# A change to a kernel

A Trainium2 kernel in raw Bass. Each change is traced through the code before it is run; then its result is given, and at the end why.

## The inputs

From the reference program:

~~~python
kernel_name = 'mk_xattn_ffn_d4_seqx_r4_09db22'
~~~

The reference program's inputs, by name, type and shape:

~~~text
x: float32 [4, 512, 256]
ctx_1024: float32 [4, 64, 256]
L0_xattn_Wq: float32 [256, 256]
L0_xattn_bq: float32 [256]
L0_xattn_Wkv: float32 [256, 512]
L0_xattn_bkv: float32 [512]
L0_xattn_Wo: float32 [256, 256]
L0_xattn_bo: float32 [256]
L0_ffn_router_w: float32 [256, 8]
L0_ffn_gate_proj: float32 [8, 256, 704]
L0_ffn_up_proj: float32 [8, 256, 704]
L0_ffn_down_proj: float32 [8, 704, 256]
L1_xattn_fm_w: float32 [16, 16]
L1_xattn_fm_b: float32 [16]
L1_xattn_fc_w: float32 [256, 512]
L1_xattn_fc_b: float32 [256]
L1_ffn_w_ln1: float32 [256]
L1_ffn_w_ln2: float32 [256]
L1_ffn_W_kvd: float32 [256, 64]
L1_ffn_W_qd: float32 [256, 64]
L1_ffn_W_ku: float32 [64, 128]
L1_ffn_W_qu: float32 [64, 128]
L1_ffn_W_vu: float32 [64, 256]
L1_ffn_W_ropeq: float32 [64, 128]
L1_ffn_W_ropek: float32 [256, 128]
L1_ffn_W_o: float32 [256, 256]
L1_ffn_Wg_s: float32 [256, 256]
L1_ffn_Wu_s: float32 [256, 256]
L1_ffn_Wd_s: float32 [256, 256]
L1_ffn_Wg_r: float32 [7, 256, 256]
L1_ffn_Wu_r: float32 [7, 256, 256]
L1_ffn_Wd_r: float32 [7, 256, 256]
L1_ffn_W_router: float32 [256, 7]
L1_ffn_routing_bias: float32 [7]
L2_ffn_w_gate: float32 [704, 256]
L2_ffn_w_up: float32 [704, 256]
L2_ffn_w_down: float32 [256, 704]
L3_xattn_w_q: float32 [256, 256]
L3_xattn_b_q: float32 [256]
L3_xattn_w_k: float32 [256, 256]
L3_xattn_b_k: float32 [256]
L3_xattn_w_v: float32 [256, 256]
L3_xattn_b_v: float32 [256]
L3_xattn_w_o: float32 [256, 256]
L3_xattn_b_o: float32 [256]
L3_ffn_Wg: float32 [256, 8]
L3_ffn_W1: float32 [8, 256, 512]
L3_ffn_W2: float32 [8, 256, 512]
L3_ffn_W3: float32 [8, 512, 256]
~~~

## The kernel

This version passes the check below. Parts that the changes do not touch are left out, as marked.

~~~python
from contextlib import ExitStack
import numpy as np
import concourse.bass as bass
from concourse import mybir
ALU = mybir.AluOpType
ACT = mybir.ActivationFunctionType
F32 = mybir.dt.float32
BF16 = mybir.dt.bfloat16
I32 = mybir.dt.int32
U32 = mybir.dt.uint32
AX_X = mybir.AxisListType.X
P = 128
B, S, D = 4, 512, 256
T = B * S // P
TB = S // P
KC = D // P
L = 64
H, HD = 16, 16
HC = H // KC
SCALE = HD ** -0.5
LAT = 64
HH = HD // 2
NE = 8
TOP = 2
LN_EPS, RMS_EPS, L2_EPS = 1e-5, 1e-5, 1e-12
ROUTED = (TOP * B * S + NE * (P - 1)) // P
SLOTS = ROUTED * P
# ... lines 28 to 30 left out
def _constants():
# ... lines 32 to 54 left out
    inv = np.float32(1.0) / np.float32(10000.0) ** (np.arange(0, HH, 2, dtype=np.float32) / np.float32(HH))
# ... lines 56 to 67 left out
class Semaphores:
# ... lines 69 to 75 left out
    def __call__(self, name):
        self.made.append(self.nc.alloc_semaphore(f"{self.tag}_{name}"))
        return self.made[-1]
def bcast(ap, axis, n):
    ap = ap.unsqueeze(axis)
    shape = list(ap.shape)
    shape[axis] = n
    return ap.broadcast_to(shape)
# ... lines 84 to 87 left out
def build(nc, ctx, ins, out):
    def sb(name, shape, dt=F32):
        return ctx.enter_context(nc.sbuf_tensor(name, shape, dt))
    consts = sb("consts", [P, ins["consts"].shape[1]])
    def const(k):
        return consts[:, CONST[k][0]:CONST[k][1]]
    ident, ones = const("ident"), const("ones")
    x = sb("x", [P, T, D])
    inner = sb("inner", [P, T, D])
    xn = sb("xn", [P, T, D])
    xnT = sb("xnT", [P, KC, T * P])
    ctx_tok = sb("ctx_tok", [L, B, D])
# ... lines 100 to 105 stand in the diff
    x_rows = nc.dram_tensor("x_rows", [B * S, D], F32, kind="Internal").ap()
    y_slots = nc.dram_tensor("y_slots", [SLOTS, D], F32, kind="Internal").ap()
    RING = 16
    pool_sem = lambda n: ctx.enter_context(nc.semaphore(n))
    weights_loaded = [ctx.enter_context(nc.semaphore(f"weights_loaded{n}")) for n in range(2)]
    rows_in = [pool_sem(f"rows_in{j}") for j in range(2)]
    rows_got = [pool_sem(f"rows_got{r}") for r in range(RING)]
# ... lines 113 to 117 left out
    loads = []
# ... lines 119 to 152 left out
    w.fc1, w.bo1 = matrix("L1_xattn_fc_wT", 2 * D, D), spread("L1_xattn_fc_b", D)
    w.ln1, w.ln2 = spread("L1_ffn_w_ln1", D), spread("L1_ffn_w_ln2", D)
    w.kvd, w.qd = matrix("L1_ffn_W_kvd", D, LAT), matrix("L1_ffn_W_qd", D, LAT)
# ... lines 156 to 164 left out
    w.fm = sb("fm_diag", [P, P])
    w.fmb = sb("fm_bias", [P, 1])
    w.fm_signs = sb("fm_signs", [P, 2, P])
    w.fmb_signs = sb("fm_bias_signs", [P, 1])
    w.fmb_row = sb("fm_bias_row", [P, HD])
    with ExitStack() as st:
        sem = Semaphores(nc, st, "p")
        loaded, made, tr_done, tr_copied, prep = (sem(n) for n in (
            "loaded", "made", "tr", "trc", "prep"))
        fm_rows = st.enter_context(nc.sbuf_tensor("fm_rows", [P, HD], F32))
        tp = st.enter_context(nc.psum_tensor("ctx_tp", [P, KC, B * L], F32))
        ctx_load = st.enter_context(nc.sbuf_tensor("ctx_load", [P, B * L // P, D], F32))
        with nc.Block() as block:
            FIRST = 7
            @block.sync
            def _(sp):
# ... lines 181 to 185 left out
                sp.dma_start(w.fmb_row[:], ins["L1_xattn_fm_b"].partition_broadcast(P)).then_inc(loaded, 16)
                sp.dma_start(fm_rows[:], ins["L1_xattn_fm_wT"]).then_inc(loaded, 16)
                sp.dma_start(w.fmb[:], ins["L1_xattn_fm_b8"]).then_inc(loaded, 16)
                for dst, src in loads[0:first_loads]:
                    sp.dma_start(dst, src).then_inc(weights_loaded[0], 16)
            @block.vector
            def _(dve):
# ... lines 193 to 198 stand in the diff
                nc.vector.tensor_copy(ones_h[:], ones).then_inc(prep, 1)
                dve.wait_ge(made, 1)
                for half, sign in ((slice(0, P // 2), 1.0), (slice(P // 2, P), -1.0)):
                    for u in range(2):
                        nc.vector.tensor_scalar(w.fm_signs[:, u, half], w.fm[:, u * P // 2:(u + 1) * P // 2], sign, None, ALU.mult)
                    nc.vector.tensor_scalar(w.fmb_signs[half, :], w.fmb[half, :], sign, None, ALU.mult).then_inc(prep, 1)
                dve.wait_ge(tr_done, 1)
                nc.vector.tensor_copy(ctxT[:].rearrange("p k b l -> p k (b l)"), tp[:]).then_inc(prep, 1)
                for k in range(KC):
                    nc.vector.tensor_copy(ctxT2[:, k], bcast(tp[:, k, :].rearrange("p (b l) -> p b l", b=B), 2, 2))\
                        .then_inc(prep, 1)
            @block.tensor
            def _(pe):
                pe.wait_ge(loaded, 16 * FIRST)
                for t in range(B * L // P):
                    for k in range(KC):
                        last = nc.tensor.transpose(tp[:, k, t * P:(t + 1) * P], ctx_load[:, t, k * P:(k + 1) * P], ident)
                last.then_inc(tr_done, 1)
    def stay_busy(to, count):
        columns = to.shape[-1] // P
        for _ in range(count):
            nc.tensor.matmul(to.rearrange("p (a c) -> p a c", c=P), ident_h[:], bcast(ones_h[:], 1, columns), start=True, stop=True)
    def normalise(tag, x, xn, rms_weight=None, router=None, stats=None, stats_of_xn=None, arriving=None, early=()):
        with ExitStack() as st:
            sem = Semaphores(nc, st, tag)
            tmp = lambda n, s: st.enter_context(nc.sbuf_tensor(f"{tag}_{n}", s, F32))
            stats_done, step, rooted, xn_ready, turned, copied = (sem(n) for n in (
                "stats", "step", "root", "xn", "turned", "copied"))
            st6 = tmp("st6", [P, T, 6]) if stats is None else stats
            mean, var, dif = tmp("mean", [P, T]), tmp("var", [P, T]), tmp("dif", [P, T])
            m2, root, rstd = tmp("m2", [P, T]), tmp("root", [P, T]), tmp("rstd", [P, T])
            tp = [st.enter_context(nc.psum_tensor(f"{tag}_tp{j}", [P, KC, P], F32)) for j in range(4)]
            idle = st.enter_context(nc.psum_tensor(f"{tag}_idle", [P, S], F32))
# ... lines 232 to 236 left out
            with nc.Block() as block:
                if arriving is not None or early:
                    @block.sync
                    def _(sp):
                        if arriving is not None:
                            sp.wait_ge(*arriving)
                        for dst, source, loaded in early:
                            sp.dma_start(dst, source).then_inc(loaded, 16)
# ... lines 245 to 290 left out
                def _(act):
                    act.preload_act_table(ACT.Sqrt)
                    act.wait_ge(step, 8 if rms_weight is None else 9)
                    nc.scalar.activation(root[:], var[:], ACT.Sqrt).then_inc(rooted, 1)
                    for t in range(T if stats_of_xn is None else 0):
                        act.wait_ge(turned, t + 1)
                        nc.scalar.copy(xnT[:, :, t * P:(t + 1) * P], tp[t % 4][:]).then_inc(copied, 1)
                @block.tensor
                def _(pe):
# ... lines 300 to 313 left out
                    for t in range(T if stats_of_xn is None else 0):
                        if t >= 4:
                            pe.wait_ge(copied, t - 3)
                        pe.wait_ge(xn_ready, t + 1)
                        for k in range(KC):
                            last = nc.tensor.transpose(tp[t % 4][:, k, :], xn[:, t, k * P:(k + 1) * P], ident)
                        last.then_inc(turned, 1)
                        if router is None:
                            stay_busy(idle[:, 0:2 * P], 1)
                        if router is not None and t % TB == 1 and t > TB:
                            logits(t // TB - 1)
                    if router is not None:
# ... lines 326 to 333 stand in the diff
        QC, HQ = KC * SG, HC // SG
# ... lines 335 to 457 stand in the diff
                        last.then_inc(sc_made, 1)
                    def turn_outputs(t, j):
                        pe.wait_ge(o_done, t + 1)
                        for c in range(OC):
                            last = nc.tensor.transpose(ob[j][:, c * P:(c + 1) * P],
                                                       ho[:].rearrange("p h d -> p (h d)")[:, c * P:(c + 1) * P], ident)
                        last.then_inc(ot_made, 1)
# ... lines 465 to 471 left out
                    def project(t):
                        pe.wait_ge(ot_done, t + 1)
                        if positive(t):
                            pe.wait_ge(added, t)
                        for c in range(OC):
                            last = nc.tensor.matmul(yb[:], hoT[:, c, :], wo[:, c, :], start=(c == 0), stop=(c == OC - 1))
                        last.then_inc(y_made, 1)
# ... lines 479 to 509 left out
                        body(i)
                    body(PAIR - 1, last_pair=True)
                    turn_outputs(T - 1, 1)
                    project(T - 1)
                @block.scalar
# ... lines 515 to 526 stand in the diff
                    def copy_outputs(t, j):
                        act.wait_ge(ot_made, t + 1)
                        nc.scalar.copy(hoT[:].rearrange("p c q -> p (c q)"), ob[j][:]).then_inc(ot_done, 1)
                    def copy_probs(t, j):
                        for half in range(2):
                            act.wait_ge(pt_made, t * 2 + half + 1)
                            nc.scalar.copy(pT[:, 4 * half:4 * half + 4, :].rearrange("p r q -> p (r q)"), sc[j][:, half, :])\
# ... lines 534 to 557 left out
                def _(dve):
                    def less_maximum(t, j):
# ... lines 560 to 563 left out
                        nc.vector.tensor_tensor(pr[j][:], s3, bcast(mx[:], 2, L), ALU.subtract).then_inc(less_done, 1)
                    def sums(t, j):
# ... lines 566 to 568 left out
                        nc.vector.reciprocal(rs[j][:], sm[:]).then_inc(rec_done, 1)
                    def divide(t, j):
                        dve.wait_ge(rec_done, t + 1)
                        dve.wait_ge(o_made, t + 1)
                        nc.vector.tensor_tensor(ho[:], ob[j][:].rearrange("p (h d) -> p h d", d=VD),
# ... lines 574 to 579 stand in the diff
                        nc.vector.bn_stats(st6[:, t, :], x[:, t, :])
                    def body(i, first=False, last_pair=False):
                        t = i * 2
                        if not first:
                            divide(t - 1, 1)
                            statistics(t - 2)
# ... lines 586 to 605 left out
    def cross_attention_turned(tag, wq, wk, wv, wo, bq, bk, bv, bo, loads=()):
# ... lines 607 to 609 left out
        U = UT * P
        UNITS = T // UT
        PER_B = S // U
        PAIRS = H // 2
        assert R == 2 * HD and P == 2 * L
        with ExitStack() as st:
            sem = Semaphores(nc, st, tag)
            tmp = lambda n, s: st.enter_context(nc.sbuf_tensor(f"{tag}_{n}", s, F32))
            ps = lambda n, s: st.enter_context(nc.psum_tensor(f"{tag}_{n}", s, F32))
            kd = tmp("kd", [P, B, KC, 2, L])
            vd = tmp("vd", [P, B, PAIRS, 2, HD])
# ... lines 621 to 624 left out
            qb, ob, rb = (ps(n, [P, KC, U]) for n in ("qb", "ob", "rb"))
            sum_to, spread_to = (const(n).rearrange("p (v c) -> p v c", c=2 * HD) for n in ("sumto", "spread"))
            yb = ps("yb", [P, UT, D])
            prep = st.enter_context(ExitStack())
            tmp_p = lambda n, s: prep.enter_context(nc.sbuf_tensor(f"{tag}_{n}", s, F32))
            kT, vt = tmp_p("kT", [P, KC, B, L]), tmp_p("vt", [P, B, H, HD])
            k_made, k_done, v_made, v_done = (sem(n) for n in ("kmade", "kdone", "vmade", "vdone"))
# ... lines 632 to 646 left out
                def _(pool):
                    nc.gpsimd.memset(nm_parts[:], 0.0)
                    nc.gpsimd.tensor_copy(pick[:].rearrange("p g (a l) -> p (g a) l", l=L), bcast(const("pick"), 2, L))
                    nc.gpsimd.tensor_tensor(x[:], x[:], bcast(bo[:], 1, T), ALU.add)
# ... lines 651 to 669 left out
            qT = tmp("qT", [P, 2, KC, U])
# ... lines 671 to 673 left out
            q_made, q_done, s_made, max_done, nm_turned, nm_copied, st_made, exp_done, o_made, o_copied, sums_made, rec_done, \
                rec_spread, o_done, y_made, added, nm_split, nm_step = (sem(n) for n in (
# ... lines 676 to 680 left out
                    def _(sp):
                        for dst, src in loads:
                            sp.dma_start(dst, src).then_inc(weights_loaded[1], 16)
                        sp.wait_ge(weights_loaded[1], 16 * len(loads))
# ... lines 685 to 841 left out
                    def invert(u):
                        dve.wait_ge(sums_made, u + 1)
                        nc.vector.reciprocal(rc[:], rb[:, 0, 0:P]).then_inc(rec_done, 1)
# ... lines 845 to 850 left out
                    def add(u):
                        dve.wait_ge(y_made, u + 1)
                        nc.vector.tensor_tensor(x[:, u * UT:(u + 1) * UT, :], yb[:], x[:, u * UT:(u + 1) * UT, :], ALU.add)\
                            .then_inc(added, 1)
                    def statistics(u):
                        dve.wait_ge(added, u + 1)
                        for t in range(u * UT, (u + 1) * UT):
                            nc.vector.bn_stats(st6[:, t, :], x[:, t, :])
# ... lines 859 to 874 left out
    def latent_attention(tag, x):
# ... lines 876 to 878 left out
        SIDE = 4
        GROUPS = B * H // SIDE
        SLOTS_HELD = 4
        assert len(Q_PARTS) * HD == P
        with ExitStack() as st:
# ... lines 884 to 899 left out
            qr, kr = (weights.enter_context(nc.sbuf_tensor(f"{tag}_{n}", s, F32)) for n, s in (
# ... lines 901 to 903 left out
                def _(dve):
                    half = HH * H // 2
                    for dst, src in ((qr[:], w.ropeq[:]), *((kr[:, k, :], w.ropek[:, k, :]) for k in range(KC))):
                        nc.vector.tensor_scalar(dst[:, 0:half], src[:, half:], -1.0, None, ALU.mult)
                        nc.vector.tensor_copy(dst[:, half:], src[:, 0:half])
            with ExitStack() as s2:
                sem2 = Semaphores(nc, s2, f"{tag}p")
                ps2 = lambda n, s: s2.enter_context(nc.psum_tensor(f"{tag}p_{n}", s, F32))
# ... lines 912 to 965 left out
                    def _(act):
                        with act.Fori(0, B) as b:
                            for n in range(2):
                                act.wait_ge(lat_made, b * 2 + n + 1)
                                nc.scalar.copy(lat[n][:], lp[n][0:LAT, :]).then_inc(lat_done, 1)
                            act.wait_ge(v_made, b + 1)
                            nc.scalar.copy(va[:, bass.ts(b, TB), :, :].rearrange("p t h d -> p t (h d)"), vp[:])\
                                .then_inc(v_done, 1)
# ... lines 974 to 1015 left out
                    def _(pool):
                        with pool.Fori(0, B) as b:
                            for n, (both, done) in enumerate(((sin_k, k_done), (sin_q, q_done))):
                                pool.wait_ge(both, b + 2)
                                pool.wait_ge(split_done[n], b * 2 + 1)
                                nc.gpsimd.tensor_tensor(whole[n], t1[n], t2[n], ALU.add).then_inc(done, 1)
# ... lines 1022 to 1042 left out
            TILE = P // SIDE
# ... lines 1044 to 1050 left out
            with ExitStack() as s2:
                sem2 = Semaphores(nc, s2, f"{tag}a")
                ps2 = lambda n, s: s2.enter_context(nc.psum_tensor(f"{tag}a_{n}", s, F32))
# ... lines 1054 to 1084 left out
                with nc.Block() as block:
# ... lines 1086 to 1121 left out
                        def invert(o):
                            dve.wait_ge(sums_in, (o + 1) * 16)
                            nc.vector.reciprocal(rc[:], sums[:]).then_inc(rec_done, 1)
# ... lines 1125 to 1129 left out
                        def add(t):
                            dve.wait_ge(out_made, t + 1)
                            nc.vector.tensor_tensor(x[:, t, :], bank[t % 3][:, 0:D], x[:, t, :], ALU.add).then_inc(added, 1)
                            if t:
                                statistics(t - 1)
                        def statistics(t):
                            dve.wait_ge(added, t + 1)
                            nc.vector.bn_stats(st6[:, t, :], x[:, t, :])
# ... lines 1138 to 1230 left out
                    def _(pe):
# ... lines 1232 to 1295 left out
                        def project(t):
                            if t < 3:
                                pe.wait_ge(max_done, HEADS * TB)
                            else:
                                pe.wait_ge(added, t - 2)
                            pe.wait_ge(y_made, (t // TB + 1) * KC)
                            for k in range(KC):
                                last = nc.tensor.matmul(bank[t % 3][:, 0:D], yT[:, k, t * P:(t + 1) * P], w.o1[:, k, :],
                                                        start=(k == 0), stop=(k == KC - 1))
                            last.then_inc(out_made, 1)
                        for k in range(TB):
                            values(GROUPS - 1, k)
# ... lines 1308 to 1314 stand in the diff
        assert NB % 2 == 1
        with ExitStack() as st:
            tmp = lambda n, s, dt=F32: st.enter_context(nc.sbuf_tensor(f"{tag}_{n}", s, dt))
            wt = [tmp(f"wt{k}", [P, T]) for k in range(TOP)]
            slot = [tmp(f"slot{k}", [P, T], U32) for k in range(TOP)]
            owner = tmp("owner", [P, ROUTED], I32)
# ... lines 1321 to 1323 left out
            if shared:
                NB = (TOP * B * S + E * (P - 1)) // P
                with ExitStack() as s2:
                    kept = s2.enter_context(nc.semaphore(f"{tag}_kept"))
# ... lines 1328 to 1332 left out
                    with ExitStack() as s3:
                        beside_route = SharedExpert(s3, f"{tag}s", *shared, F, into, fills, kept)
                        with ExitStack() as s4:
                            lp = s4.enter_context(nc.psum_tensor(f"{tag}_lp", [P, T, NE], F32))
                            normalise(f"{tag}n", x, xn, rms_weight, (lp, wr, E), st6, early=beside_route.weights)
                            route(tag, lp, E, wt, slot, owner, token, bias, x, outer, beside_route)
                    kept_blocks(tag, kept_gu, kept_d, (kept, 16 * len(fills[0] + fills[1])), F, NB, E, owner, token)
            else:
                with ExitStack() as s2:
                    lp = s2.enter_context(nc.psum_tensor(f"{tag}_lp", [P, T, NE], F32))
# ... lines 1343 to 1365 stand in the diff
                            if n >= RING:
                                pool.wait_ge(used, n - RING + 1)
                            pool.indirect_dma_start(got[:, n % RING, :], None, y_slots[0:NB * P, :], bass.IndirectOffsetOnAxis(
                                ap=slot[n % TOP][:, n // TOP:n // TOP + 1], axis=0)).then_inc(rows_got[n % RING], 16)
                    @block.sync
                    def _(sp):
                        if result is not None:
                            tiles = result.rearrange("b (t p) d -> p (b t) d", p=P)
                            STORES = ((0, 4), (4, 8), (8, 12), (12, 14), (14, 15), (15, 16))
                            for lo, hi in STORES:
                                sp.wait_ge(used, hi * TOP)
                                sp.dma_start(tiles[:, lo:hi, :], into[:, lo:hi, :]).then_inc(stored, 16)
                            sp.wait_ge(stored, 16 * len(STORES))
                    @block.vector
                    def _(dve):
                        for n in range(T * TOP):
                            t, k = n // TOP, n % TOP
                            dve.wait_ge(rows_got[n % RING], 16 * (layer * T * TOP // RING + n // RING + 1))
                            if n:
                                dve.wait_ge(used, n)
                            nc.vector.scalar_tensor_tensor(into[:, t, :], got[:, n % RING, :], wt[k][:, t:t + 1], into[:, t, :],
                                                           ALU.mult, ALU.add).then_inc(used, 1)
# ... lines 1388 to 1392 left out
    class SharedExpert:
        def __init__(self, st, tag, w_gate, w_up, w_down, F, into, fills, kept):
            self.FC, self.into, self.fills, self.kept, self.tag = F // P, into, fills, kept, tag
            FC = self.FC
            sem = Semaphores(nc, st, tag)
# ... lines 1398 to 1405 left out
        def banks(self, st):
            ps = lambda n, s: st.enter_context(nc.psum_tensor(f"{self.tag}_{n}", s, F32))
            self.gp, self.up, self.yp = ps("gp", [P, self.FC, S]), ps("up", [P, self.FC, S]), [ps(f"yp{j}", [P, 2, D]) for j in range(2)]
# ... lines 1409 to 1450 left out
        def add(self, dve, b):
            for g in range(2):
                dve.wait_ge(self.y_made, b * 2 + g + 1)
                tiles = slice(b * TB + g * 2, b * TB + g * 2 + 2)
                nc.vector.tensor_tensor(self.into[:, tiles, :], self.yp[g][:], self.into[:, tiles, :], ALU.add).then_inc(self.added, 1)
    def route(tag, lp, E, wt, slot, owner, token, bias, x, outer, beside=None, rows=None):
        NB = ROUTED
        with ExitStack() as st:
            sem = Semaphores(nc, st, f"{tag}r")
            tmp = lambda n, s, dt=F32: st.enter_context(nc.sbuf_tensor(f"{tag}r_{n}", s, dt))
            ps = lambda n, s: st.enter_context(nc.psum_tensor(f"{tag}r_{n}", s, F32))
# ... lines 1462 to 1466 left out
            cnt, over, nb, part, first = tmp("cnt", [P, NE]), tmp("over", [P, NE, T]), tmp("nb", [P, NE]), \
# ... lines 1468 to 1480 left out
            if beside is None:
                idle = ps("idle", [P, S])
# ... lines 1483 to 1667 left out
    def blocks(tag, w_gate, w_up, w_down, F, NB, experts_n, owner, token, rounds=None):
# ... lines 1669 to 1875 left out
                def _(sp):
                    for n in range(NB):
                        sp.wait_ge(y_copied, n + 1)
                        sp.dma_start(y_slots.rearrange("(n p) d -> n p d", p=P)[n], yb[n % 2][:]).then_inc(rows_out[n % 2], 16)
                    sp.wait_ge(rows_out[0], 16 * (before[0] + (NB + 1) // 2))
                    sp.wait_ge(rows_out[1], 16 * (before[1] + NB // 2))
                @block.gpsimd
                def _(pool):
                    for n in range(NB):
                        if n >= 2:
                            pool.wait_ge(x_turned, n - 1)
                        nc.gpsimd.tensor_copy(index[n % 2][:], token[:, n:n + 1]).then_inc(index_ready, 1)
                        pool.wait_ge(index_ready, n + 1)
                        nc.gpsimd.tensor_tensor(spare[:], const("place"), const("place"), ALU.add)
                        pool.indirect_dma_start(xb[n % 2][:], None, x_rows, bass.IndirectOffsetOnAxis(ap=index[n % 2][:], axis=0))\
                            .then_inc(rows_in[n % 2], 16)
# ... lines 1892 to 2001 left out
            idle = ps("idle", [P, S])
# ... lines 2003 to 2041 left out
                    def add(b):
                        for n in range(2):
                            g = b * 2 + n
                            dve.wait_ge(picked, g + 1)
                            nc.vector.tensor_tensor(x[:, g * 2:g * 2 + 2, :], yp[g % 2][:], x[:, g * 2:g * 2 + 2, :],
                                                    ALU.add).then_inc(added, 1)
# ... lines 2048 to 2109 left out
        for dst, src, n, (am, sc, rc, a, mg), result, before in jobs:
# ... lines 2111 to 2114 left out
        for am, sc, rc, a, mg, src, dst, result, before in parts:
            nc.vector.tensor_reduce(am, src, AX_X, ALU.max, apply_absolute_value=True).then_inc(done, 1)
        for j, (am, sc, rc, a, mg, src, dst, result, before) in enumerate(parts):
            after(j, 1)
            nc.vector.tensor_scalar(rc, am, SIXTH_UP, 1e-12, ALU.mult, ALU.max).then_inc(done, 1)
        for am, sc, rc, a, mg, src, dst, result, before in parts:
# ... lines 2121 to 2123 left out
        for j, (am, sc, rc, a, mg, src, dst, result, before) in enumerate(parts):
            after(j, 2)
            nc.vector.reciprocal(rc, rc).then_inc(done, 1)
        for j, (am, sc, rc, a, mg, src, dst, result, before) in enumerate(parts):
            after(j, 4)
            nc.vector.tensor_tensor(v3(a), src, bcast(rc, 2, FP4_BLOCK), ALU.mult).then_inc(done, 1)
        for j, (am, sc, rc, a, mg, src, dst, result, before) in enumerate(parts):
            after(j, 5)
            nc.vector.tensor_scalar(mg.bitcast(U32), a.bitcast(U32), EXPONENT, None, ALU.bitwise_and).then_inc(done, 1)
        for j, (am, sc, rc, a, mg, src, dst, result, before) in enumerate(parts):
            after(j, 6)
            nc.vector.tensor_scalar(mg, mg, 1.0, HALVES_OF_ONE, ALU.max, ALU.mult).then_inc(done, 1)
        for j, (am, sc, rc, a, mg, src, dst, result, before) in enumerate(parts):
            after(j, 7)
            nc.vector.tensor_tensor(a, a, mg, ALU.add).then_inc(done, 1)
        for j, (am, sc, rc, a, mg, src, dst, result, before) in enumerate(parts):
            after(j, 8)
            nc.vector.tensor_tensor(a, a, mg, ALU.subtract).then_inc(done, 1)
        for j, (am, sc, rc, a, mg, src, dst, result, before) in enumerate(parts):
# ... lines 2143 to 2146 left out
        dst, src, n, (am, sc, rc, a, mg), result, before = job
# ... lines 2148 to 2200 left out
        def banks(self, st):
            self.tp = [st.enter_context(nc.psum_tensor(f"{self.tag}_tp{k}", [P, 512], F32)) for k in range(2)]
# ... lines 2203 to 2220 left out
        def copy(self, act):
            for n, (m, parts, dst) in enumerate(self.jobs):
                act.wait_ge(self.turned, n + 1)
                nc.scalar.copy(dst, self.tp[n % 2][0:dst.shape[0], 0:dst.shape[1]]).then_inc(self.copied, 1)
    def fp4_feed_forward(tag, F, weights):
# ... lines 2226 to 2228 left out
        with ExitStack() as st:
# ... lines 2230 to 2247 left out
            with nc.Block() as block:
# ... lines 2249 to 2273 left out
                    def add(n):
                        dve.wait_ge(y_made, n + 2)
                        nc.vector.tensor_tensor(x[:, n, :], yp[:], x[:, n, :], ALU.add).then_inc(added, 1)
# ... lines 2277 to 2327 left out
                def _(pe):
# ... lines 2329 to 2361 left out
                    pe.sem_inc(added, 1)
                    pe.sem_inc(y_made, 1)
# ... lines 2364 to 2377 left out
                    turn_hidden(T - 1)
                    down(T - 2)
                    down(T - 1)
    fp4_weights = Fp4Weights("f2w", 704)
    stages = [
        lambda: (normalise("n0", x, xn, arriving=(weights_loaded[0], 16 * first_loads)),
# ... lines 2384 to 2391 stand in the diff
                         bias=w.rbias, outer=x),
        lambda: (normalise("n5", x, xn, stats=st6), nearest_context("c2")),
        lambda: (normalise("n6", x, xn), fp4_feed_forward("f2", 704, fp4_weights)),
        lambda: (normalise("n7", x, xn), cross_attention_turned("a3", w.q3, w.k3, w.v3, w.o3, w.bq3, w.bk3, w.bv3, w.bo3)),
        lambda: experts("e3", 2, x, w.router[2], ins["L3_ffn_W1"], ins["L3_ffn_W2"], ins["L3_ffn_W3"], 512,
                        result=out),
# ... lines 2398 to 2432 left out
~~~

## The check

Each version is built for the chip and then run in the instruction-level simulator with its race detector on. The run must end, and the outputs must be finite and agree with the reference within bounds. A version can fail by a data race, a semaphore race, a deadlock, NaN or inf, wrong values, a read of memory that it has not written, or a refusal by the build. The simulator fills memory that was never written with NaN and refuses most reads of bytes that still belong to an earlier tile. The race detector takes semaphore waits and drains, with what follows from them, as order. Queue order serves between TensorE's matmuls and transposes, except in the row-tile case below; on another engine it does not order a compute instruction's write after an earlier compute instruction's read, whatever the distance. It also counts as data races, when nothing orders them, two engines on one PSUM bank and 32-partition quadrant, reads included; two matmuls from different row tiles of one tiling mode into one bank and quadrant; and two Pool instructions in which different Q7 cores both read or both write the same 16 partitions, the cores being counted from each operand's start partition. A wait on an engine's compute instruction covers its earlier compute instructions. Most reads of SBUF or PSUM bytes last written under another tensor's name are refused, padding included.

## Change 1, to the kernel above

~~~diff
--- before.py
+++ after.py
@@ -100,6 +100,7 @@
     ctxT = sb("ctxT", [P, KC, B, L])
     ctxT2 = sb("ctxT2", [P, KC, B, 2, L])
     st6 = sb("stats", [P, T, 6])
+    eps = sb("eps", [P, 1])
     ident_h = sb("ident_h", [P, P], BF16)
     causal_h = sb("causal_h", [P, P], BF16)
     before_h, ones_h = sb("before_h", [P, P], BF16), sb("ones_h", [P, P], BF16)
@@ -193,6 +194,7 @@
                 dve.wait_ge(loaded, 16 * FIRST)
                 nc.vector.tensor_tensor(w.fm[:].rearrange("p (h d) -> p h d", d=HD), bcast(fm_rows[:], 1, HC),
                                         bcast(const("head8"), 2, HD), ALU.mult).then_inc(made, 1)
+                nc.vector.memset(eps[:], LN_EPS)
                 nc.vector.tensor_copy(ident_h[:], ident).then_inc(prep, 1)
                 nc.vector.tensor_copy(causal_h[:], const("causal")).then_inc(prep, 1)
                 nc.vector.tensor_copy(before_h[:], const("before")).then_inc(prep, 1)
@@ -326,8 +328,8 @@
                         logits(B - 1)
                         for b in range(B):
                             turn_logits(b)
-    def cross_attention(tag, wq, wk, wv, wo, bq, bk, bv, bo, features=False, loads=()):
-        SG = 2 if features else 1
+    def feature_attention(tag, layer, wt, slot, NB, fp4, wo, bo):
+        SG = 2
         VD = HD * SG
         OC = H * VD // P
         PAIRS = H // 2
@@ -335,123 +337,159 @@
         with ExitStack() as st:
             sem = Semaphores(nc, st, tag)
             tmp = lambda n, s: st.enter_context(nc.sbuf_tensor(f"{tag}_{n}", s, F32))
-            ps = lambda n, s: st.enter_context(nc.psum_tensor(f"{tag}_{n}", s, F32))
             kd = tmp("kd", [P, B, QC, HQ, L])
             vd = tmp("vd", [P, B, PAIRS, 2, VD])
+            prep = st.enter_context(ExitStack())
+            tmp_p = lambda n, s: prep.enter_context(nc.sbuf_tensor(f"{tag}_{n}", s, F32))
+            ps_p = lambda n, s: prep.enter_context(nc.psum_tensor(f"{tag}_{n}", s, F32))
+            kT, vt, vz = tmp_p("kT", [P, QC, B, L]), tmp_p("vt", [P, B, H, VD]), tmp_p("vz", [P, B, D])
+            moments, root, rstd = tmp_p("moments", [P, T, 2]), tmp_p("root", [P, T]), tmp_p("rstd", [P, T])
+            got = inner
+            fp4.banks(prep)
+            kp, vp = [ps_p(f"kp{c}", [P, 2, B * L]) for c in range(2)], [ps_p(f"vp{c}", [P, 2, D]) for c in range(2)]
+            tp = [ps_p(f"tp{j}", [P, KC, P]) for j in range(2)]
+            used, counted, aggregated, rooted, inverted, xn_ready, turned, copied = (sem(n) for n in (
+                "used", "cnt", "agg", "root", "inv", "xn", "turned", "copied"))
+            k_made, k_done, k_scaled, v_made, v_done, v_exp = (sem(n) for n in (
+                "kmade", "kdone", "kscaled", "vmade", "vdone", "vexp"))
+            with nc.Block() as block:
+                @block.gpsimd
+                def _(pool):
+                    for n in range(T * TOP):
+                        if n >= RING:
+                            pool.wait_ge(used, n - RING + 1)
+                        pool.indirect_dma_start(got[:, n % RING, :], None, y_slots[0:NB * P, :], bass.IndirectOffsetOnAxis(
+                            ap=slot[n % TOP][:, n // TOP:n // TOP + 1], axis=0)).then_inc(rows_got[n % RING], 16)
+                @block.tensor
+                def _(pe):
+                    for g in range(QC):
+                        last = nc.tensor.matmul(kp[g // 2][:, g % 2, :], w.fm_signs[:, g % 2, :],
+                                                ctxT[:, g // 2].rearrange("p b l -> p (b l)"), start=True, stop=True)
+                    last.then_inc(k_made, 1)
+                    for b in range(B):
+                        for k in range(KC):
+                            last = nc.tensor.matmul(vp[b // 2][:, b % 2, k * P:(k + 1) * P], ctxT2[:, k, b].rearrange("p a l -> p (a l)"),
+                                                    w.fm[:], start=True, stop=True)
+                        last.then_inc(v_made, 1)
+                    fp4.turn(pe)
+                    pe.wait_ge(k_done, KC)
+                    for t in range(T):
+                        if t % TB == 0:
+                            if t == T - TB:
+                                pe.wait_ge(used, T * TOP - 2)
+                            stay_busy(kp[0][:].rearrange("p a c -> p (a c)"), 16)
+                        pe.wait_ge(xn_ready, t + 1)
+                        if t >= 2:
+                            pe.wait_ge(copied, t - 1)
+                        for k in range(KC):
+                            last = nc.tensor.transpose(tp[t % 2][:, k, :], xn[:, t, k * P:(k + 1) * P], ident)
+                        last.then_inc(turned, 1)
+                @block.scalar
+                def _(act):
+                    act.preload_act_table(ACT.Exp)
+                    act.wait_ge(k_made, 1)
+                    for c in range(KC):
+                        nc.scalar.activation(kT[:, 2 * c:2 * c + 2].rearrange("p g b l -> p (g b l)"),
+                                             kp[c][:].rearrange("p a c -> p (a c)"), ACT.Exp,
+                                             bias=w.fmb_signs[:, 0:1]).then_inc(k_done, 1)
+                    for b in range(B):
+                        act.wait_ge(v_done, b + 1)
+                        for s in range(SG):
+                            nc.scalar.activation(vt[:, b, :, s * HD:(s + 1) * HD],
+                                                 vz[:, b, :].rearrange("p (h d) -> p h d", d=HD), ACT.Exp,
+                                                 scale=(1.0, -1.0)[s]).then_inc(v_exp, 1)
+                    act.preload_act_table(ACT.Sqrt)
+                    fp4.copy(act)
+                    for b in range(B):
+                        act.wait_ge(aggregated, (b + 1) * TB)
+                        nc.scalar.activation(root[:, b * TB:(b + 1) * TB], moments[:, b * TB:(b + 1) * TB, 1], ACT.Sqrt,
+                                             bias=eps[:, 0:1]).then_inc(rooted, 1)
+                        for t in range(b * TB, (b + 1) * TB):
+                            act.wait_ge(turned, t + 1)
+                            nc.scalar.copy(xnT[:, :, t * P:(t + 1) * P], tp[t % 2][:]).then_inc(copied, 1)
+                @block.vector
+                def _(dve):
+                    def add(t):
+                        for n in range(t * TOP, (t + 1) * TOP):
+                            dve.wait_ge(rows_got[n % RING], 16 * (layer * T * TOP // RING + n // RING + 1))
+                            if n:
+                                dve.wait_ge(used, n)
+                            nc.vector.scalar_tensor_tensor(x[:, t, :], got[:, n % RING, :], wt[n % TOP][:, t:t + 1], x[:, t, :],
+                                                           ALU.mult, ALU.add).then_inc(used, 1)
+                    def statistics(t):
+                        dve.wait_ge(used, (t + 1) * TOP)
+                        nc.vector.bn_stats(st6[:, t, :], x[:, t, :]).then_inc(counted, 1)
+                    def aggregate(t):
+                        dve.wait_ge(counted, t + 1)
+                        nc.vector.bn_aggr(moments[:, t, :], st6[:, t, :]).then_inc(aggregated, 1)
+                    def invert(b):
+                        dve.wait_ge(rooted, b + 1)
+                        nc.vector.reciprocal(rstd[:, b * TB:(b + 1) * TB], root[:, b * TB:(b + 1) * TB]).then_inc(inverted, 1)
+                    def apply(t):
+                        dve.wait_ge(inverted, t // TB + 1)
+                        nc.vector.tensor_scalar(xn[:, t, :], x[:, t, :], moments[:, t, 0:1], rstd[:, t:t + 1],
+                                                ALU.subtract, ALU.mult).then_inc(xn_ready, 1)
+                    def key(b, g):
+                        nc.vector.tensor_tensor(kd[:, b, g], bcast(kT[:, g, b, :], 1, HQ), bcast(const("head4"), 2, L), ALU.mult)
+                    def value(b):
+                        dve.wait_ge(v_exp, SG * (b + 1))
+                        nc.vector.tensor_tensor(vd[:, b], vt[:, b].rearrange("p (r a) d -> p r a d", a=2),
+                                                bcast(bcast(const("parity"), 1, PAIRS), 3, VD), ALU.mult)
+                    for b in range(B):
+                        dve.wait_ge(v_made, b // 2 * 2 + 2)
+                        nc.vector.tensor_tensor(vz[:, b, :].rearrange("p (h d) -> p h d", d=HD),
+                                                vp[b // 2][:, b % 2, :].rearrange("p (h d) -> p h d", d=HD),
+                                                bcast(w.fmb_row[:], 1, H), ALU.add).then_inc(v_done, 1)
+                    dve.wait_ge(k_done, KC)
+                    nc.vector.tensor_scalar(kT[:].rearrange("p g b l -> p (g b l)"), kT[:].rearrange("p g b l -> p (g b l)"),
+                                            D ** -0.5, None, ALU.mult).then_inc(k_scaled, 1)
+                    dve.wait_ge(k_scaled, 1)
+                    for t in range(T):
+                        add(t)
+                        if t >= 1:
+                            statistics(t - 1)
+                        if t >= 2:
+                            aggregate(t - 2)
+                        key(t // QC, t % QC)
+                        if 4 <= t < 4 + B:
+                            value(t - 4)
+                        if t % TB == 2 and t > TB:
+                            invert(t // TB - 1)
+                            for j in range(TB):
+                                apply((t // TB - 1) * TB + j)
+                    statistics(T - 1)
+                    aggregate(T - 2)
+                    aggregate(T - 1)
+                    invert(B - 1)
+                    for t in range(T - TB, T):
+                        apply(t)
+            prep.close()
+            ps = lambda n, s: st.enter_context(nc.psum_tensor(f"{tag}_{n}", s, F32))
             sc = [ps(f"sc{j}", [P, KC, HC * L]) for j in range(2)]
             ob = [ps(f"ob{j}", [P, H * VD]) for j in range(2)]
             qb, yb = ps("qb", [P, 4, P]), ps("yb", [P, D])
-            prep = st.enter_context(ExitStack())
-            tmp_p = lambda n, s: prep.enter_context(nc.sbuf_tensor(f"{tag}_{n}", s, F32))
-            kT, vt, vz = tmp_p("kT", [P, QC, B, L]), tmp_p("vt", [P, B, H, VD]), tmp_p("vz", [P, B, D])
-            k_made, k_done, k_spread, v_made, v_done, v_exp, v_spread = (sem(n) for n in (
-                "kmade", "kdone", "kspread", "vmade", "vdone", "vexp", "vspread"))
-            with nc.Block() as block:
-                @block.tensor
-                def _(pe):
-                    for g in range(QC):
-                        if features:
-                            last = nc.tensor.matmul(ob[g // 2][:, g % 2 * B * L:(g % 2 + 1) * B * L], w.fm_signs[:, g % 2, :],
-                                                    ctxT[:, g // 2].rearrange("p b l -> p (b l)"), start=True, stop=True)
-                        else:
-                            for k in range(KC):
-                                last = nc.tensor.matmul(qb[:, 2 * g:2 * g + 2, :], wk[:, k, g * P:(g + 1) * P],
-                                                        ctxT[:, k].rearrange("p b l -> p (b l)"),
-                                                        start=(k == 0), stop=(k == KC - 1))
-                    last.then_inc(k_made, 1)
-                    for b in range(B):
-                        for k in range(KC):
-                            lhs = ctxT2[:, k, b].rearrange("p a l -> p (a l)")
-                            dst = sc[b // 2][:, b % 2, 0:D]
-                            if features:
-                                last = nc.tensor.matmul(dst[:, k * P:(k + 1) * P], lhs, w.fm[:], start=True, stop=True)
-                            else:
-                                last = nc.tensor.matmul(dst, lhs, wv[:, k, :], start=(k == 0), stop=(k == KC - 1))
-                        last.then_inc(v_made, 1)
-                @block.scalar
-                def _(act):
-                    if features:
-                        act.wait_ge(k_made, 1)
-                        for c in range(KC):
-                            nc.scalar.activation(kT[:, 2 * c:2 * c + 2].rearrange("p g b l -> p (g b l)"), ob[c][:], ACT.Exp,
-                                                 bias=w.fmb_signs[:, 0:1]).then_inc(k_done, 1)
-                        for b in range(B):
-                            act.wait_ge(v_done, b + 1)
-                            for s in range(SG):
-                                nc.scalar.activation(vt[:, b, :, s * HD:(s + 1) * HD],
-                                                     vz[:, b, :].rearrange("p (h d) -> p h d", d=HD), ACT.Exp,
-                                                     scale=(1.0, -1.0)[s]).then_inc(v_exp, 1)
-                @block.gpsimd
-                def _(pool):
-                    nc.gpsimd.tensor_tensor(x[:], x[:], bcast(bo[:], 1, T), ALU.add)
-                @block.vector
-                def _(dve):
-                    if not features:
-                        dve.wait_ge(k_made, 1)
-                        for c in range(KC):
-                            nc.vector.tensor_scalar(kT[:, c].rearrange("p b l -> p (b l)"),
-                                                    qb[:, 2 * c:2 * c + 2, :].rearrange("p a t -> p (a t)"),
-                                                    bk[:, c:c + 1], SCALE, ALU.add, ALU.mult).then_inc(k_done, 1)
-                    for b in range(B):
-                        dve.wait_ge(v_made, b + 1)
-                        src = sc[b // 2][:, b % 2, 0:D]
-                        if features:
-                            nc.vector.tensor_tensor(vz[:, b, :].rearrange("p (h d) -> p h d", d=HD),
-                                                    src.rearrange("p (h d) -> p h d", d=HD),
-                                                    bcast(w.fmb_row[:], 1, H), ALU.add).then_inc(v_done, 1)
-                        else:
-                            nc.vector.tensor_tensor(vt[:, b].rearrange("p h d -> p (h d)"), src, bv[:],
-                                                    ALU.add).then_inc(v_done, 1)
-                    dve.wait_ge(k_done, KC)
-                    for b in range(B):
-                        for g in range(QC):
-                            key = bcast(kT[:, g, b, :], 1, HQ)
-                            mask = bcast(const("head4" if features else "head8"), 2, L)
-                            nc.vector.tensor_tensor(kd[:, b, g], key, mask, ALU.mult).then_inc(k_spread, 1)
-                    if features:
-                        dve.wait_ge(k_spread, B * QC)
-                        nc.vector.tensor_scalar(kd[:].rearrange("p b g h l -> p (b g h l)"),
-                                                kd[:].rearrange("p b g h l -> p (b g h l)"), D ** -0.5, None,
-                                                ALU.mult).then_inc(k_spread, 1)
-                        dve.wait_ge(v_exp, SG * B)
-                    else:
-                        dve.wait_ge(v_done, B)
-                    for b in range(B):
-                        nc.vector.tensor_tensor(vd[:, b], vt[:, b].rearrange("p (r a) d -> p r a d", a=2),
-                                                bcast(bcast(const("parity"), 1, PAIRS), 3, VD), ALU.mult)\
-                            .then_inc(v_spread, 1)
-            prep.close()
             qT = tmp("qT", [P, 2, QC, P])
             pr = [tmp(f"pr{j}", [P, H, L]) for j in range(2)]
             pT, ho, hoT = tmp("pT", [P, PAIRS, P]), tmp("ho", [P, H, VD]), tmp("hoT", [P, OC, P])
             mx, sm = tmp("mx", [P, H]), tmp("sm", [P, H])
             rs = [tmp(f"rs{j}", [P, H]) for j in range(2)]
             q_made, q_done, sc_made, max_done, less_done, exp_done, sum_done, rec_done, pt_made, pt_half, o_made, \
-                o_done, ot_made, ot_done, y_made, added = (sem(n) for n in (
-                    "q", "qd", "sc", "max", "less", "exp", "sum", "rec", "pt", "ptd", "o", "od", "ot", "otd", "y", "added"))
+                o_done, ot_made, ot_done, y_made, added, biased = (sem(n) for n in (
+                    "q", "qd", "sc", "max", "less", "exp", "sum", "rec", "pt", "ptd", "o", "od", "ot", "otd", "y", "added", "biased"))
             PAIR = T // 2
-            Q_OPS = 1 if features else KC
             with nc.Block() as block:
-                if loads:
-                    @block.sync
-                    def _(sp):
-                        for dst, src in loads:
-                            sp.dma_start(dst, src).then_inc(weights_loaded[1], 16)
-                        sp.wait_ge(weights_loaded[1], 16 * len(loads))
+                @block.gpsimd
+                def _(pool):
+                    nc.gpsimd.tensor_tensor(x[:], x[:], bcast(bo[:], 1, T), ALU.add).then_inc(biased, 1)
                 @block.tensor
                 def _(pe):
                     def queries(t):
                         for g in range(QC):
-                            if features:
-                                last = nc.tensor.matmul(qb[:, g, :], w.fm_signs[:, g % 2, :], xnT[:, g // 2, bass.ts(t, P)],
-                                                        start=True, stop=True)
-                            else:
-                                for k in range(KC):
-                                    last = nc.tensor.matmul(qb[:, g, :], wq[:, k, g * P:(g + 1) * P],
-                                                            xnT[:, k, bass.ts(t, P)], start=(k == 0), stop=(k == KC - 1))
+                            last = nc.tensor.matmul(qb[:, g, :], w.fm_signs[:, g % 2, :], xnT[:, g // 2, bass.ts(t, P)],
+                                                    start=True, stop=True)
                         last.then_inc(q_made, 1)
                     def scores(t, j, b):
-                        pe.wait_ge(q_done, (t + 1) * Q_OPS)
+                        pe.wait_ge(q_done, t + 1)
                         for g in range(QC):
                             last = nc.tensor.matmul(sc[j][:, g // SG, g % SG * HQ * L:(g % SG + 1) * HQ * L], qT[:, j, g, :],
                                                     kd[:, b, g].rearrange("p h l -> p (h l)"), start=True, stop=True)
@@ -515,12 +553,7 @@
                 def _(act):
                     def queries(t, j):
                         act.wait_ge(q_made, t + 1)
-                        if features:
-                            nc.scalar.activation(qT[:, j], qb[:], ACT.Exp, bias=w.fmb_signs[:, 0:1]).then_inc(q_done, 1)
-                        else:
-                            for c in range(KC):
-                                nc.scalar.activation(qT[:, j, c, :], qb[:, c, :], ACT.Identity, bias=bq[:, c:c + 1])\
-                                    .then_inc(q_done, 1)
+                        nc.scalar.activation(qT[:, j], qb[:], ACT.Exp, bias=w.fmb_signs[:, 0:1]).then_inc(q_done, 1)
                     def exponentials(t, j):
                         act.wait_ge(less_done, t + 1)
                         nc.scalar.activation(pr[j][:], pr[j][:], ACT.Exp).then_inc(exp_done, 1)
@@ -574,6 +607,7 @@
                                                 bcast(rs[j][:], 2, VD), ALU.mult).then_inc(o_done, 1)
                     def add(t):
                         dve.wait_ge(y_made, t + 1)
+                        dve.wait_ge(biased, 1)
                         nc.vector.tensor_tensor(x[:, t, :], yb[:], x[:, t, :], ALU.add).then_inc(added, 1)
                     def statistics(t):
                         dve.wait_ge(added, t + 1)
@@ -1308,7 +1342,7 @@
                         for t in range(T):
                             project(t)
     def experts(tag, layer, x, wr, w_gate, w_up, w_down, F, rms_weight=None, shared=None, bias=None, outer=None,
-                beside=None, result=None):
+                beside=None, result=None, follow=None):
         E = NE - 1 if shared else NE
         NB = ROUTED
         into = x if outer is None else outer
@@ -1343,23 +1377,14 @@
                     normalise(f"{tag}n", x, xn, rms_weight, (lp, wr, E), st6)
                     route(tag, lp, E, wt, slot, owner, token, bias, x, outer, rows=beside)
                 blocks(tag, w_gate, w_up, w_down, F, NB, E, owner, token, beside)
+            if follow is not None:
+                follow(wt, slot, NB)
+                return
             with ExitStack() as s2:
                 sem = Semaphores(nc, s2, tag)
                 got = s2.enter_context(nc.sbuf_tensor(f"{tag}_got", [P, RING, D], F32))
                 used, stored = sem("used"), sem("stored")
-                if beside is not None:
-                    beside.banks(s2)
-                    idle = s2.enter_context(nc.psum_tensor(f"{tag}_idle", [P, S], F32))
                 with nc.Block() as block:
-                    if beside is not None:
-                        @block.tensor
-                        def _(pe):
-                            beside.turn(pe)
-                            pe.wait_ge(used, T * TOP - 4)
-                            stay_busy(idle[:], 24)
-                        @block.scalar
-                        def _(act):
-                            beside.copy(act)
                     @block.gpsimd
                     def _(pool):
                         for n in range(T * TOP):
@@ -2384,8 +2409,8 @@
                  cross_attention_turned("a0", w.q0, w.kv0[:, :, 0:D], w.kv0[:, :, D:2 * D], w.o0, w.bq0, w.bk0, w.bv0, w.bo0,
                                  loads=loads[first_loads:])),
         lambda: experts("e0", 0, x, w.router[0], ins["L0_ffn_gate_proj"], ins["L0_ffn_up_proj"], ins["L0_ffn_down_proj"], 704,
-                        beside=fp4_weights),
-        lambda: (normalise("n2", x, xn, stats=st6), cross_attention("a1", None, None, None, w.fc1, None, None, None, w.bo1, features=True)),
+                        beside=fp4_weights,
+                        follow=lambda wt, slot, NB: feature_attention("a1", 0, wt, slot, NB, fp4_weights, w.fc1, w.bo1)),
         lambda: (normalise("n3", x, inner, stats=st6, stats_of_xn=st6), normalise("r3", inner, xn, w.ln1[:], stats=st6), latent_attention("l1", inner)),
         lambda: experts("e1", 1, inner, w.router[1], *(ins[f"L1_ffn_W{m}_r"] for m in "gud"), 256, w.ln2[:],
                          shared=[ins[f"L1_ffn_W{m}_s"] for m in "gud"],
~~~

### Trace

1. Hunks in order.
 - `eps = sb("eps", [P, 1])`: a new persistent 4-byte column.
 - `nc.vector.memset(eps[:], LN_EPS)`: a VectorE write in the set-up block.
 - `cross_attention` becomes `feature_attention(tag, layer, wt, slot, NB, fp4, wo, bo)`, with SG=2.
 - A new first block holds the row gather (`got = inner`, `rows_got`, `used`), keys and values (`kp`, `vp`, `kT`, `vt`, `vz`, `kd`, `vd`), fp4 turning, and normalisation (`moments`, `root`, `rstd`, `tp`, `xn`, `xnT`).
 - Main-phase PSUM is now allocated after `prep.close()`. The bias add moves to the main block with `biased`; the non-feature branches go.
 - ScalarE `queries` keeps only the Exp form; `add` waits on `biased`.
 - `experts` gains `follow` and returns after calling it; the `beside` work in its gather block goes.
 - The stage list drops stage n2/a1 and passes it as `follow`.

2. Is `eps` written before its first read? The memset has no increment, but the read `bias=eps[:, 0:1]` comes many blocks later, after the set-up block has ended. Its neighbours touch other tensors. The operand is a legal [P,1] fp32 scalar in SBUF. Closed.

3. Do the PSUM banks fit the first block? `fp4.banks` takes two [P,512] tensors, 2 banks. Each `kp` and each `vp` is 2·256 fp32 = one bank, 4 together. Each `tp` is 1 KiB, so at most 2 more: 8 of 8. `lp` belongs to the `s2` that closes before `blocks`. After `prep.close()`, `sc` takes 2·2, `ob` 2, `qb` 1 and `yb` at most 1: again 8.
 Could the two 1 KiB `tp` share a bank and collide, TensorE writing tp[1] while ScalarE copies tp[0]? `normalise` declares four of exactly that shape and lets TensorE run up to four tiles ahead of the copies, with only `copied, t - 3`. If these were packed, that would be a conflict under the check, and that version passes; so such tensors do not share a bank. Closed.

4. SBUF. `kd` is 4·4·4·64·4 = 16 KiB, `vd` 8 KiB, and prep has kT 4, vt 8, vz 4 KiB and small columns. The main phase is as before. Among what is newly held beside it are the experts' `wt`, `slot`, `owner` and `token`, columns of tens of entries where shown; `got` of 16 KiB is gone. Total space cannot be formed because lines are left out, but visible growth is small.

5. Gather through `inner`. `inner` is [P,16,256] and RING=16, so slot n%16 fits. n=0: the DMA writes inner[:,0]. VectorE waits `rows_got[0]` at 16·(0+0+1)=16. n=16: Pool waits `used` ≥ 1, the read of slot 0, and then reuses it; VectorE waits 32. n=31: Pool waits 16, VectorE waits rows_got[15] at 32. Each semaphore gets two increments of 16, so layer 1's expectation of 16·(2+...) still holds. One slot has one DMA in flight at a time. Does anybody need old `inner` bytes? The next visible user is `normalise("n3", x, inner...)`, which writes it. The `y_slots` stores were waited for in `blocks` through `rows_out`. Closed.

6. Keys. TensorE writes four [P,256] matmuls into `kp[0]`, `kp[1]`, each start=True with no accumulation, so a cleared bit costs nothing (the Trainium skill's PSUM page: bits, not data, are cleared). `k_made` 1 frees ScalarE, which writes kT and makes `k_done` 2. VectorE waits 2, scales kT in place with `D ** -0.5`, then waits `k_scaled`. `key(t // QC, t % QC)` covers b=0..3, g=0..3 over t=0..15. Multiplying by the mask after the scale gives the same kd as scaling afterwards. Is `stay_busy(kp[0])` able to overwrite unread keys? TensorE first does `pe.wait_ge(k_done, KC)`, 2, so both reads are over.

7. Values. For b=0 VectorE waits v_made 2, for b=2 waits 4; so TensorE never writes the vp bank being read. ScalarE waits v_done b+1, makes two v_exp per b. `value(b)` runs at t=4..7 and waits 2(b+1). Shapes: vt[:,b] is [P,16,32] viewed as [P,8,2,32], matching vd[:,b]. Closed.

8. Statistics. At t=1, `statistics(0)` waits used 2, made by add(0). At t=2, `aggregate(0)` waits counted 1. At t=5, aggregate(3) makes aggregated 4. ScalarE's first root waits 4, reads moments[:,0:4,1] and adds eps inside the square root. At t=6 `invert(0)` waits rooted 1, and `apply(0..3)` waits inverted 1. The mean operand is covered too: aggregated → ScalarE → rooted → invert. Middle: t=10 has aggregate up to 8, so aggregated 9 ≥ 8. Last: aggregate(14), aggregate(15) make 16, invert(3) waits rooted 4. x[:,t] is final under `used` before `bn_stats`. Each apply writes its own xn slice.

9. Is there a cycle among TensorE, ScalarE and VectorE? TensorE at t=12 waits `used` ≥ 30, made by add(14). VectorE reaches t=14 after invert(1) at t=10, which needs rooted 2; ScalarE gets there after turned 4, TensorE's first batch, fed by apply at t=6. VectorE's invert(2) at t=14 needs rooted 3, hence turned 8, fed by apply at t=10. add(14) precedes this invert. invert(3) needs turned 12, fed by the applies at t=14. TensorE's transposes at t wait copied t-1, made by ScalarE in that order. No cycle.

10. fp4 work. TensorE issues `fp4.turn` after the value matmuls and before the `xn` loop; ScalarE issues `fp4.copy` after the exponentials, whose inputs need only earlier TensorE work. The turn's body is left out, but the removed block paired it only with `copy` plus independent adds, so its other inputs already stood ready before that block. The removed wait on `used`, T*TOP-4, fed only a warm-up. `used` is now the new function's own semaphore.

11. Bias. The old Pool add ran after normalisation; the new one is in the main block, after the first block's reads of x. VectorE `add(t)` waits `biased` 1 before touching x; `statistics(t)` waits `added`. No visible main-phase instruction reads x earlier. TensorE uses `xnT`, which was written before the block ended. Closed.

12. Does n3 still find its statistics? `st6` is first used for bn_aggr in the first block, then rewritten by the main block's `statistics`, which n3 consumes through `stats=st6`. The reads finish before that block starts. Freed kT and moments bytes become qT and others only in the next block, which writes before reading in the printed lines.

13. Do the leftovers match? `Q_OPS` becomes one, equal to one q_done per tile, and `scores` waits t+1. `NB` is 39, so the gather slice is 39·128 rows. `follow` receives the same `wt`, `slot` while their stack is open. Lines 479-509 and 1388-1392 are left out; no printed line still reads a removed name.

14. Weighing: no fault follows from the printed lines. The riskiest new access is the reuse of `inner` as gather ring and the x updates feeding statistics; `pool.wait_ge(used, n - RING + 1)` and `dve.wait_ge(used, (t + 1) * TOP)` close these. Remaining doubt lies in unseen fp4 lines and the space total. The forecast is a pass.

Verdict before the run: it passes the check (chance of passing: 83 in 100).

### Result

The version passed the check. It also gave the right result on a Trainium2 chip.

## Why change 1 passed

A near version failed with a data race:

~~~text
PsumBankConflict: PSUM bank conflict (core 0): DVE READ(a1_vp0) and the earlier PE WRITE(a1_vp0) both use PSUM bank 4, partitions 0-31, and nothing orders them: the earlier instruction is PE instruction #2133 and engine DVE is only synchronized with PE instructions through #2131.
Prior Instruction I-2941 :  PE Matmult out=[dt.float32@a1_vp0_set+384:[[512, 128], [1, 128]]] in=[dt.float32@fm_diag_set:[[128, 128], [1, 128]], dt.float32@ctxT2_set+640:[[1024, 128], [1, 128]]] start_tensor_calc=True stop_tensor_calc=True tile_size=(128, 128) tile_position=(0, 0)  update:S[a1_vmade]++1
[cut]
~~~

From that version to this one:

~~~diff
--- before.py
+++ after.py
@@ -437,5 +437,5 @@
                                                 bcast(bcast(const("parity"), 1, PAIRS), 3, VD), ALU.mult)
                     for b in range(B):
-                        dve.wait_ge(v_made, b + 1)
+                        dve.wait_ge(v_made, b // 2 * 2 + 2)
                         nc.vector.tensor_tensor(vz[:, b, :].rearrange("p (h d) -> p h d", d=HD),
                                                 vp[b // 2][:, b % 2, :].rearrange("p (h d) -> p h d", d=HD),
~~~

The place where the near version broke is the value bank. `vp` is `[P, 2, D]`, 2·256 fp32 = 2 KiB, so batches 0 and 1 share one bank and batches 2 and 3 the other. With a wait for its own half alone, VectorE would read one half to form `vz` while TensorE may still be writing the other.

This version waits `dve.wait_ge(v_made, b // 2 * 2 + 2)`: 2, 2, 4, 4 for b=0 to 3. No read of a `vp` tensor starts before both batches in it are written, and that block has no later writer of it.

The near version waited `b + 1`. Its message names the write at `a1_vp0+384` from `ctxT2_set+640`. These offsets are 256+128 and 512+128, hence b=1, k=1, which is #2133. VectorE was synchronised only through #2131, the last matmul of b=0, so the read at wait value 1 is the conflicting one.

The deciding rule is in the check and the message, and the Trainium skill's PSUM page agrees: two engines on one bank and quadrant collide even at disjoint columns, and the chip does not arbitrate. The near version on a chip: not run.

The trace in hindsight. Step 10 passes over VectorE when it says that the exponentials' inputs need only earlier TensorE work: the value exponentials wait for VectorE's `v_done`, and since that add waits only for `v_made`, the order it found still holds. Step 7 decided it: it computed the waits 2 and 4 and closed the `vp` bank. Step 14 ranked the `inner` ring as the riskiest access, while the near run failed at the bank of step 7.

Step 10 rested on the left-out body of `fp4.turn`. Step 4 could form no space total. Step 3 inferred from `normalise` that 1 KiB PSUM tensors do not share a bank, and steps 11 and 12 took order from the end of a block. The pass settles these for the simulator, and the correct chip run agrees.

To carry over. When several matmul results are packed into one PSUM tensor and another engine reads them piece by piece, check that the reader waits not only for the piece it reads but for the last write into that bank and quadrant, or that the later writes there wait for its read.
